# A change to a kernel

A Trainium2 kernel in Tile. Each change is traced through the code before it is run; then its result is given, and at the end why.

## The inputs

From the reference program:

~~~python
kernel_name = 'mk_seq_postln_d2_jaxref_r4_35d30b'
~~~

The reference program's inputs, by name, type and shape:

~~~text
L0_attn_hidden_states: float32 [2, 1024, 512]
L0_attn_W_in: float32 [512, 2096]
L0_attn_conv_w: float32 [1056, 4]
L0_attn_conv_b: float32 [1056]
L0_attn_A_log: float32 [16]
L0_attn_D_skip: float32 [16]
L0_attn_dt_bias: float32 [16]
L0_attn_norm_w: float32 [1024]
L0_attn_W_out: float32 [1024, 512]
L0_ffn_weight: float32 [512, 512]
L0_ffn_scale: float32 [512]
L1_attn_w_y: float32 [512, 512]
L1_attn_b_y: float32 [512]
L1_attn_w_x: float32 [512, 512]
L1_attn_b_x: float32 [512]
L1_attn_conv_w: float32 [4, 512]
L1_attn_conv_b: float32 [512]
L1_attn_a_param: float32 [512]
L1_attn_w_ig: float32 [512, 512]
L1_attn_b_ig: float32 [512]
L1_attn_w_ag: float32 [512, 512]
L1_attn_b_ag: float32 [512]
L1_attn_w_out: float32 [512, 512]
L1_attn_b_out: float32 [512]
L1_ffn_gate_w: int32 [2048, 512]
L1_ffn_gate_scale: float32 [2048]
L1_ffn_up_w: int32 [2048, 512]
L1_ffn_up_scale: float32 [2048]
L1_ffn_down_w: int32 [512, 2048]
L1_ffn_down_scale: float32 [512]
~~~

## The kernel

This version passes the check below.

~~~python
import itertools
from contextlib import ExitStack
import concourse.bass as bass
import concourse.tile as tile
from concourse import mybir
from concourse.masks import make_identity
from concourse._compat import with_exitstack
F32 = mybir.dt.float32
F32R = mybir.dt.float32r
I32 = mybir.dt.int32
AF = mybir.ActivationFunctionType
ALU = mybir.AluOpType
PSUM = bass.MemoryType.PSUM
P = 128
TB = 512
NJ = TB // P
D = 512
NK = D // P
DI = 1024
NX = DI // P
NS = 16
NH = 16
HD = 64
FF = 2048
NF = FF // P
LN_EPS = 1e-5
LOG_FLOOR = -1.0e4
EXP_MAX = 88.72283
@with_exitstack
def model_kernel(ctx: ExitStack, tc: tile.TileContext, t: dict, out: bass.AP):
    nc = tc.nc
    ctx.enter_context(nc.allow_non_contiguous_dma(reason="small parameter columns"))
    BATCH, SEQ, _ = t["L0_attn_hidden_states"].shape
    NBLK = BATCH * SEQ // TB
    BPS = SEQ // TB
    xin = t["L0_attn_hidden_states"].rearrange("b (k j p) d -> (b k) p j d", p=P, j=NJ)
    xout = out.rearrange("b (k j p) d -> (b k) p j d", p=P, j=NJ)
    x_mid = tc.dram_tile([NBLK, P, NJ, D], F32, name="x_mid")
    cp = ctx.enter_context(tc.tile_pool(name="const", bufs=1))
    sp = ctx.enter_context(tc.tile_pool(name="small", bufs=2))
    ps = ctx.enter_context(tc.tile_pool(name="ps", bufs=8, space=PSUM))
    def bank(name):
        return ps.tile([P, 512], F32, tag="mm", name=name)
    first_layer, before_last = ExitStack(), ExitStack()
    op = first_layer.enter_context(tc.tile_pool(name="outer", bufs=1, side="right"))
    mp = before_last.enter_context(tc.tile_pool(name="mamba", bufs=1))
    IN_DIM = t["L0_attn_W_in"].shape[1]
    w_in = mp.tile([P, NK, IN_DIM], F32, tag="w_in", name="w_in")
    L = mp.tile([P, NH, TB], F32, tag="L", name="L")
    def tokens():
        return op.tile([P, NJ, D], F32, tag="x", name="x", bufs=3)
    X = [tokens() for _ in range(3)]
    w_in_src = t["L0_attn_W_in"].rearrange("(k p) c -> p k c", p=P)
    nc.sync.dma_start(X[0][:, 0:2], xin[0][:, 0:2])
    nc.scalar.dma_start(w_in[:, :, 2 * DI : IN_DIM], w_in_src[:, :, 2 * DI : IN_DIM])
    nc.sync.dma_start(X[0][:, 2:NJ], xin[0][:, 2:NJ])
    nc.sync.dma_start(w_in[:, :, DI : 2 * DI], w_in_src[:, :, DI : 2 * DI])
    def column(name, n, pool=cp, dma=nc.scalar):
        c = pool.tile([P, n], F32, tag=name, name=name)
        dma.dma_start(c, t[name].rearrange("(m p) -> p m", p=P))
        return c
    def row(name, n, pool=cp, dma=nc.scalar, tag=None):
        r = pool.tile([P, n], F32, tag=tag or name, name=name)
        dma.dma_start(r, t[name].partition_broadcast(P))
        return r
    dtb = row("L0_attn_dt_bias", NH)
    alog = row("L0_attn_A_log", NH)
    cw_src, cb_src = t["L0_attn_conv_w"], t["L0_attn_conv_b"]
    NBC = 2 * NS
    cwr = cp.tile([NBC, 4], F32, tag="cwr", name="cwr")
    nc.scalar.dma_start(cwr, cw_src[DI : DI + NBC])
    cbr = cp.tile([NBC, 1], F32, tag="cbr", name="cbr")
    nc.scalar.dma_start(cbr, cb_src[DI : DI + NBC].rearrange("(p o) -> p o", o=1))
    nc.sync.dma_start(w_in[:, :, 0:DI], w_in_src[:, :, 0:DI])
    taps = L[:NX, 0, :].rearrange("m (p k) -> m p k", k=4)
    nc.scalar.dma_start(taps, cw_src[0:DI].rearrange("(m p) k -> m p k", p=P))
    vecs = L[: 2 * NX, 1, :P]
    nc.scalar.dma_start(vecs[0:NX], cb_src[0:DI].rearrange("(m p) -> m p", p=P))
    nc.scalar.dma_start(vecs[NX:], t["L0_attn_norm_w"].rearrange("(m p) -> m p", p=P))
    skips = row("L0_attn_D_skip", NH)
    nc.sync.dma_start(X[1], xin[1])
    w_out = op.tile([P, NX, D], F32, tag="w_out", name="w_out")
    nc.sync.dma_start(w_out, t["L0_attn_W_out"].rearrange("(m p) o -> p m o", p=P))
    nc.sync.dma_start(X[2], xin[2])
    ident = cp.tile([P, P], F32, tag="ident", name="ident")
    make_identity(nc, ident)
    ones = cp.tile([P, 1], F32, tag="ones", name="ones")
    nc.gpsimd.memset(ones, 1.0)
    eps = cp.tile([P, 1], F32, tag="eps", name="eps")
    nc.gpsimd.memset(eps, LN_EPS)
    id4 = cp.tile([P, NJ, P], mybir.dt.bfloat16, tag="id4", name="id4")
    nc.vector.tensor_copy(id4, ident.unsqueeze(1).to_broadcast([P, NJ, P]))
    NR = 48
    pick = cp.tile([NR, NH], F32R, tag="pick", name="pick")
    nc.vector.tensor_tensor(pick, ident[:NR, 0:NH], ident[:NR, 32 : 32 + NH], ALU.add)
    pickn = cp.tile([NR, NH, NS], F32R, tag="pickn", name="pickn")
    nc.vector.tensor_copy(
        pickn, pick.bitcast(F32).unsqueeze(2).to_broadcast([NR, NH, NS])
    )
    pickc = cp.tile([NBC, 8, NS], F32, tag="pickc", name="pickc")
    nc.vector.tensor_copy(pickc, ident[:NBC, NS:NBC].unsqueeze(1).to_broadcast([NBC, 8, NS]))
    same = cp.tile([P, 2, HD], F32, tag="same", name="same")
    nc.vector.tensor_reduce(
        same[:, :, 0:1], ident.rearrange("p (r hh n) -> p hh r n", r=4, hh=2),
        axis=mybir.AxisListType.XY, op=ALU.add,
    )
    nc.vector.tensor_copy(same[:, :, 1:HD], same[:, :, 0:1].to_broadcast([P, 2, HD - 1]))
    def columns_of_layer():
        pw = bank("pw")
        for k in range(4):
            nc.tensor.transpose(
                pw[:, k * NX : (k + 1) * NX], taps[:, :, k : k + 1].rearrange("m p o -> m (p o)"),
                ident[:NX, :NX],
            )
        nc.tensor.transpose(pw[:, 4 * NX : 6 * NX], vecs, ident[: 2 * NX, : 2 * NX])
        cols = cp.tile([P, 6, NX], F32, tag="cols", name="cols")
        nc.scalar.copy(cols, pw[:, : 6 * NX].rearrange("p (a m) -> p a m", m=NX))
        dskip = cp.tile([P, NX], F32, tag="dskip", name="dskip")
        for hh in range(2):
            nc.gpsimd.tensor_copy(
                dskip[hh * HD : (hh + 1) * HD, :],
                skips[hh * HD : (hh + 1) * HD].rearrange("p (m two) -> p two m", two=2)[:, hh],
            )
        cwx = cols[:, 0:4, :].rearrange("p k m -> p m k")
        return cwx, cols[:, 4, :], cols[:, 5, :], dskip
    early = bank("early")
    for _ in range(14):
        nc.tensor.matmul(early[:, :P], ident, ident, start=True, stop=True)
    def exponents():
        endless = cp.tile([P, NH], F32, tag="endless", name="endless")
        nc.vector.tensor_scalar(endless, alog, EXP_MAX, LOG_FLOOR, ALU.is_gt, ALU.mult)
        rootA = cp.tile([P, NH], F32, tag="rootA", name="rootA")
        nc.vector.tensor_scalar(rootA, alog, EXP_MAX, None, ALU.is_le)
        nc.vector.tensor_tensor(rootA, rootA, alog, ALU.mult)
        nc.scalar.activation(rootA, rootA, AF.Exp, scale=0.5)
        rootN = cp.tile([P, NH], F32, tag="rootN", name="rootN")
        nc.vector.tensor_scalar(rootN, rootA, -1.0, None, ALU.mult)
        return endless, rootA, rootN
    def softplus(o, z, n):
        def tmp(k):
            return sp.tile([P, n], F32, tag=f"sp{k}", name=f"sp{k}", bufs=1)
        e, r, s, s2, p = (tmp(k) for k in range(5))
        nc.vector.scalar_tensor_tensor(e, z, -1.0, z, ALU.mult, ALU.min)
        nc.scalar.activation(e, e, AF.Exp)
        nc.vector.tensor_scalar(r, e, 2.0, None, ALU.add)
        nc.vector.reciprocal(r, r)
        nc.vector.tensor_tensor(s, e, r, ALU.mult)
        nc.vector.tensor_tensor(s2, s, s, ALU.mult)
        nc.vector.tensor_scalar(p, s2, 1.0 / 15.0, None, ALU.mult)
        for d in (13, 11, 9, 7, 5, 3):
            nc.vector.scalar_tensor_tensor(p, p, 1.0 / d, s2, ALU.add, ALU.mult)
        nc.vector.scalar_tensor_tensor(p, p, 1.0, s, ALU.add, ALU.mult)
        nc.vector.tensor_scalar(r, z, 0.0, None, ALU.max)
        nc.vector.scalar_tensor_tensor(o, p, 2.0, r, ALU.mult, ALU.add)
    def transposed(pool, b, X, tags=("xT",), split=False, bufs=1, by_act=False):
        pieces = [
            pool.tile([P, NK, TB], F32R if split else F32, tag=tag, name=f"{tag}{b}", bufs=bufs)
            for tag in tags
        ]
        xT = pieces[0]
        for k in range(NK):
            pt = bank("pt")
            for j in range(NJ):
                nc.tensor.transpose(
                    pt[:, j * P : (j + 1) * P], X[b][:, j, k * P : (k + 1) * P], ident
                )
            if split:
                nc.scalar.copy(xT[:, k, :], pt)
                nc.vector.tensor_tensor(
                    pieces[1][:, k, :], pt, xT[:, k, :].bitcast(F32), ALU.subtract
                )
            elif k % 2 or by_act:
                nc.scalar.copy(xT[:, k, :], pt)
            else:
                nc.vector.tensor_copy(xT[:, k, :], pt)
        return pieces
    def layernorm(x, n=NJ, engine=nc.vector):
        mv = sp.tile([P, NJ, 2], F32, tag="mv", name="mv")
        for j in range(n):
            st = sp.tile([P, 6], F32, tag="st", name="st", bufs=4)
            nc.vector.bn_stats(st, x[:, j, :])
            nc.vector.bn_aggr(mv[:, j, :], st)
        rs = sp.tile([P, NJ, 1], F32, tag="rs", name="rs")
        nc.scalar.activation(rs[:, :n], mv[:, :n, 1:2], AF.Sqrt, bias=eps)
        nc.vector.reciprocal(rs[:, :n], rs[:, :n])
        for j in range(n):
            engine.tensor_scalar(
                x[:, j, :], x[:, j, :], mv[:, j, 0:1], rs[:, j, :], ALU.subtract, ALU.mult
            )
    def causal_conv(acc, xpad, w):
        for k in range(3):
            nc.vector.scalar_tensor_tensor(
                acc, xpad[:, k : k + TB], w[:, k : k + 1], acc, ALU.mult, ALU.add
            )
    def weave(main, fill, plan, rest=True):
        for i, _ in enumerate(main):
            for _ in range(plan[i] if i < len(plan) else 0):
                next(fill, None)
        for _ in fill if rest else ():
            pass
    def alternate(a, b):
        for step in a:
            yield step
            yield next(a, None)
            yield next(b, None)
        yield from b
    carry = mp.tile([P, NX + 1, 3], F32, tag="carry", name="carry")
    a2 = mp.tile([P, NJ, NR], F32, tag="a2", name="a2")
    nc.vector.memset(a2, 0.0)
    zeros = mp.tile([P, 1], F32, tag="zeros", name="zeros")
    nc.vector.memset(zeros, 0.0)
    def tmp(name):
        return mp.tile([P, TB], F32, tag="tmp", name=name, bufs=6)
    def convolved(pm, n, b, row, w, bias, dst, xpad):
        started(pm, n, b, row, w, bias, dst, xpad)()
    def started(pm, n, b, row, w, bias, dst, xpad):
        if b % BPS == 0:
            nc.gpsimd.memset(xpad[:n, 0:3], 0.0)
        else:
            nc.gpsimd.tensor_copy(xpad[:n, 0:3], carry[:n, row, :])
        acc = tmp("acc")
        nc.scalar.activation(acc[:n, :], pm[:n, :], AF.Identity, bias=bias, scale=w[:, 3:4])
        if b % BPS < BPS - 1:
            nc.gpsimd.tensor_copy(carry[:n, row, :], xpad[:n, TB : TB + 3])
        def rest():
            causal_conv(acc[:n, :], xpad[:n, :], w)
            nc.scalar.activation(dst, acc[:n, :], AF.Silu)
        return rest
    def in_proj(xT, lo, n, name):
        pm = bank(name)
        for k in range(NK):
            nc.tensor.matmul(
                pm[:n, :], w_in[:, k, lo : lo + n], xT[:, k, :],
                start=(k == 0), stop=(k == NK - 1),
            )
        return pm
    def pieces(x):
        r = mp.tile([NR, TB], F32R, tag="rows", name="rows", bufs=2)
        nc.scalar.copy(r, x)
        nc.vector.tensor_tensor(r[32:NR], x[32:NR], r[32:NR].bitcast(F32), ALU.subtract)
        return r
    def head(b, st):
        if b >= 3:
            X.append(tokens())
            nc.sync.dma_start(X[b], xin[b])
        xT = st["xT"] = transposed(mp, b, X, bufs=2, by_act=b > 0)[0]
        pm = bank("pbc")
        half = TB // 2
        for k in range(NK):
            for i in range(2):
                nc.tensor.matmul(
                    pm[i * 64 : i * 64 + NR, :half], w_in[:, k, 2 * DI : IN_DIM],
                    xT[:, k, i * half : (i + 1) * half], start=(k == 0), stop=(k == NK - 1),
                )
        rows = mp.tile([P, 3 + TB], F32, tag="xpad", name="rpad", bufs=3)
        for i in range(2):
            nc.scalar.copy(
                rows[:NR, 3 + i * half : 3 + (i + 1) * half], pm[i * 64 : i * 64 + NR, :half]
            )
        BC = st["BC"] = mp.tile([NBC, TB], F32, tag="BC", name="BC")
        def mix():
            convolved(rows[:, 3:], NBC, b, NX, cwr, cbr, BC, rows)
        if b:
            mix()
        yield
        z = sp.tile([P, NJ, NH], F32, tag="z", name="z")
        dt = st["dt"] = sp.tile([P, NJ, NH], F32, tag="dt", name="dt")
        a = sp.tile([P, NJ, NH], F32, tag="a", name="a")
        pdt = bank("pdt")
        for j in range(NJ):
            nc.tensor.transpose(
                pdt[:, j * NH : (j + 1) * NH], rows[32:NR, 3 + j * P : 3 + (j + 1) * P],
                ident[32:NR, 32:NR],
            )
        nc.vector.tensor_tensor(
            z, pdt[:, : NJ * NH].rearrange("p (j h) -> p j h", h=NH),
            dtb.unsqueeze(1).to_broadcast([P, NJ, NH]), ALU.add,
        )
        softplus(dt.rearrange("p j h -> p (j h)"), z.rearrange("p j h -> p (j h)"), NJ * NH)
        nc.vector.tensor_tensor(a, dt, rootA.unsqueeze(1).to_broadcast([P, NJ, NH]), ALU.mult)
        nc.vector.scalar_tensor_tensor(
            a, a, 1.0e18, rootN.unsqueeze(1).to_broadcast([P, NJ, NH]), ALU.min, ALU.mult
        )
        nc.vector.tensor_tensor(a, a, endless.unsqueeze(1).to_broadcast([P, NJ, NH]), ALU.min)
        for lo in (0, 32):
            nc.vector.tensor_scalar(a2[:, :, lo : lo + NH], a, LOG_FLOOR, None, ALU.max)
        yield
        pa = bank("pa")
        for j in range(NJ):
            nc.tensor.transpose(pa[:NR, j * P : (j + 1) * P], a2[:, j, :], ident)
        dA, cum = tmp("dA")[:NR], tmp("cum")[:NR]
        r = st["r"] = mp.tile([NR, TB], F32R, tag="rows", name="rows", bufs=2)
        nc.scalar.activation(dA, pa[:NR, :], AF.Exp)
        nc.scalar.copy(r, dA)
        if b == 0:
            yield
        nc.vector.tensor_tensor(r[32:NR], dA[32:NR], r[32:NR].bitcast(F32), ALU.subtract)
        nc.vector.memset(r.bitcast(F32).rearrange("r (j t) -> r j t", t=P)[:, :, 0:1], 0.0)
        if b == 0:
            mix()
            yield
        for j in range(NJ):
            w = slice(j * P, (j + 1) * P)
            nc.vector.tensor_tensor_scan(
                cum[:, w], dA[:, w], zeros[:NR].to_broadcast([NR, P]), 1.0, ALU.mult, ALU.add
            )
        st["rc"] = pieces(cum)
        yield
    def parts(b, st):
        xT, BC = st["xT"], st["BC"]
        xc = st["xc"] = op.tile([P, NX, TB], F32, tag="xc", name="xc", bufs=2)
        def inner(m):
            px = in_proj(xT, DI + m * P, P, "px")
            xpad = mp.tile([P, 3 + TB], F32, tag="xpad", name="xpad", bufs=3)
            nc.scalar.copy(xpad[:, 3:], px)
            return started(px, P, b, m, cwx[:, m, :], cbx[:, m : m + 1], xc[:, m, :], xpad)
        def crows():
            pc = bank("pc")
            nc.tensor.matmul(pc, pickc.rearrange("r h n -> r (h n)"), BC, start=True, stop=True)
            st["CT"] = tmp("CT")
            nc.scalar.copy(st["CT"], pc)
        def grams():
            pgm = bank("pgm")
            pbt = bank("pbt")
            for j in range(NJ):
                s = slice(j * P, (j + 1) * P)
                nc.tensor.matmul(pgm[:, s], BC[:NS, s], st["CT"][:NS, s], start=True, stop=True)
                nc.tensor.transpose(pbt[:, j * NS : (j + 1) * NS], BC[:NS, s], ident[:NS, :NS])
            st["gm"] = mp.tile([P, TB], F32, tag="gm", name="gm")
            nc.scalar.copy(st["gm"], pgm)
            st["bt"] = sp.tile([P, NJ, NS], F32, tag="bt", name="bt", bufs=1)
            nc.vector.tensor_copy(
                st["bt"], pbt[:, : NJ * NS].rearrange("p (j n) -> p j n", n=NS)
            )
        def spans():
            cdec = st["cdec"] = mp.tile([P, 2, TB], F32, tag="cdec", name="cdec")
            over = st["over"] = sp.tile([P, 2, NJ], F32, tag="over", name="over")
            for q in range(2):
                pe = bank("pe")
                nc.tensor.matmul(
                    pe, pickn[:, 8 * q : 8 * q + 8, :].rearrange("r h n -> r (h n)"), st["rc"],
                    start=True, stop=True,
                )
                nc.vector.tensor_tensor(cdec[:, q, :], pe, st["CT"], ALU.mult)
                nc.vector.tensor_copy(
                    over[:, q, :].unsqueeze(2),
                    pe.rearrange("p (j t) -> p j t", t=P)[:, :, P - 1 : P],
                )
        def scans(h0):
            for h in range(h0, h0 + 4):
                pl = bank("pl")
                nc.tensor.matmul(
                    pl, pick[:, h : h + 1].to_broadcast([NR, P]), st["r"], start=True, stop=True
                )
                nc.vector.tensor_tensor_scan(
                    L[:, h, :], pl, id4.rearrange("p j t -> p (j t)"), 0.0, ALU.mult, ALU.add
                )
        def weigh(h0):
            w = slice(h0, h0 + 4)
            if "bdec" not in st:
                st["bdec"] = mp.tile([P, NJ, NH, NS], F32, tag="bdec", name="bdec")
            ends = L[:, w, :].rearrange("p h (j t) -> p j h t", t=P)[:, :, :, P - 1 : P]
            nc.vector.tensor_tensor(
                st["bdec"][:, :, w, :], ends.to_broadcast([P, NJ, 4, NS]),
                st["bt"].unsqueeze(2).to_broadcast([P, NJ, 4, NS]), ALU.mult,
            )
            for h in range(h0, h0 + 4):
                nc.gpsimd.tensor_tensor(L[:, h, :], L[:, h, :], st["gm"], ALU.mult)
        return inner, crows, grams, spans, scans, weigh
    def project(b, st):
        inner, crows, grams, spans, scans, weigh = parts(b, st)
        inner(0)()
        crows()
        yield
        inner(1)()
        yield
        grams()
        inner(2)()
        yield
        spans()
        for m in range(3, NX):
            inner(m)()
            if m < 7:
                scans(4 * m - 12)
                weigh(4 * m - 12)
            yield
        st["dtx"] = by_token(st, 0)
        yield
    def opening(st, own, g, coming):
        inner, crows, grams, spans, scans, weigh = parts(0, st)
        first = inner(0)
        later = [inner(1)]
        next(own)
        first()
        next(own)
        later.append(inner(2))
        scans(0)
        later.append(inner(3))
        next(own)
        crows()
        later.pop(0)()
        later.append(inner(4))
        grams()
        spans()
        weigh(0)
        later.pop(0)()
        scans(4)
        weigh(4)
        later.append(inner(5))
        next(g)
        later.pop(0)()
        scans(8)
        weigh(8)
        later.append(inner(6))
        next(coming)
        later.pop(0)()
        scans(12)
        weigh(12)
        later.append(inner(7))
        for conv in later:
            next(g)
            conv()
        st["dtx"] = by_token(st, 0)
    def by_token(st, c):
        dt, xc = st["dt"], st["xc"]
        s = slice(c * P, (c + 1) * P)
        dtx = []
        for q in range(2):
            w = slice(4 * q, 4 * q + 4)
            pt = bank("pxt")
            for i in range(4):
                nc.tensor.transpose(pt[:, i * P : (i + 1) * P], xc[:, 4 * q + i, s], ident)
            dtx.append(mp.tile([P, 8, HD], F32, tag="dtx", name="dtx", bufs=4))
            nc.vector.tensor_tensor(
                dtx[q], pt.rearrange("p (h d) -> p h d", d=HD),
                dt[:, c, 8 * q : 8 * q + 8].unsqueeze(2).to_broadcast([P, 8, HD]), ALU.mult,
            )
            nc.gpsimd.tensor_tensor(
                xc[:, w, s], xc[:, w, s], dskip[:, w].unsqueeze(2).to_broadcast([P, 4, P]),
                ALU.mult,
            )
        return dtx
    def recur(b, H, st):
        cdec, over, bdec, xc, dtx = (st[n] for n in ("cdec", "over", "bdec", "xc", "dtx"))
        for c in range(NJ):
            s = slice(c * P, (c + 1) * P)
            first = b % BPS == 0 and c == 0
            pys = [bank(f"py{i}")[:, : 2 * P].rearrange("p (q t) -> p q t", q=2) for i in range(4)]
            if not first:
                for q in range(2):
                    for i in range(4):
                        w = slice(32 * i, 32 * i + 32)
                        nc.tensor.matmul(
                            pys[i][:, q, :], H[w, q, :], cdec[w, q, s], start=(q == 0), stop=False,
                            skip_group_check=True,
                        )
            for i in range(4):
                for q in range(2):
                    for hh in range(2):
                        h = 8 * q + 2 * i + hh
                        nc.tensor.matmul(
                            pys[i][hh * HD : (hh + 1) * HD, q, :], dtx[q][:, 2 * i + hh, :],
                            L[:, h, s], start=(first and q == 0), stop=(q == 1),
                            skip_group_check=True,
                        )
            if b % BPS < BPS - 1 or c < NJ - 1:
                pst = bank("pst")
                for q in range(2):
                    for i in range(4):
                        h = 8 * q + 2 * i
                        nc.tensor.matmul(
                            pst[32 * i : 32 * i + 32, q * P : (q + 1) * P],
                            bdec[:, c, h : h + 2, :].rearrange("p h n -> p (h n)"),
                            dtx[q][:, 2 * i : 2 * i + 2, :].rearrange("p h d -> p (h d)"),
                            start=True, stop=True, tile_position=(0, 32 * i),
                        )
                Hn = mp.tile([P, 2, P], F32, tag="H", name="H", bufs=2)
                nc.vector.tensor_tensor(
                    Hn, pst[:, : 2 * P].rearrange("p (q d) -> p q d", q=2),
                    same.rearrange("p h d -> p (h d)").unsqueeze(1).to_broadcast([P, 2, P]),
                    ALU.mult,
                )
                if not first:
                    for q in range(2):
                        nc.vector.scalar_tensor_tensor(
                            Hn[:, q, :], H[:, q, :], over[:, q, c : c + 1], Hn[:, q, :],
                            ALU.mult, ALU.add,
                        )
                H = Hn
            for i in range(4):
                y = xc.rearrange("p (q i) t -> p q i t", q=2)[:, :, i, s]
                nc.vector.tensor_tensor(y, y, pys[i], ALU.add)
            if c + 1 < NJ:
                dtx = by_token(st, c + 1)
            yield
        st["H"] = H
    def gates(b, st):
        g = st["g"] = op.tile([P, NX, TB], F32, tag="xc", name="g", bufs=2)
        for m in range(NX):
            pm = in_proj(st["xT"], m * P, P, "pg")
            nc.scalar.activation(g[:, m, :], pm, AF.Silu)
            yield
    def gate(b, st):
        xc, g = st["xc"], st["g"]
        sums = op.tile([P, TB], F32, tag="sums", name="sums")
        for m in range(NX):
            nc.vector.tensor_tensor(xc[:, m, :], xc[:, m, :], g[:, m, :], ALU.mult)
            sq = sums if m == 0 else tmp("sq")
            nc.scalar.activation(sq, xc[:, m, :], AF.Square)
            if m:
                nc.gpsimd.tensor_tensor(sums, sums, sq, ALU.add)
        st["sums"] = sums
    def conclude(b, st):
        xc, sums = st["xc"], st["sums"]
        rms = sp.tile([P, NJ], F32, tag="rms", name="rms")
        for j in range(NJ):
            po = bank("po")
            for m in range(NX):
                nc.tensor.matmul(
                    po, xc[:, m, j * P : (j + 1) * P], w_out[:, m, :],
                    start=(m == 0), stop=(m == NX - 1),
                )
                if m == NX // 2 - 1:
                    yield
            if j == 0:
                pss = bank("pss")
                for i in range(NJ):
                    nc.tensor.matmul(
                        pss[:, i : i + 1], sums[:, i * P : (i + 1) * P], ones,
                        start=True, stop=True,
                    )
                nc.scalar.activation(rms, pss[:, :NJ], AF.Sqrt, bias=eps, scale=1.0 / DI)
                nc.vector.reciprocal(rms, rms)
            nc.vector.scalar_tensor_tensor(
                X[b][:, j, :], po, rms[:, j : j + 1], X[b][:, j, :], ALU.mult, ALU.add
            )
            yield
        layernorm(X[b])
        nc.sync.dma_start(x_mid[b], X[b])
    H, before, st = None, None, {}
    ahead = head(0, st)
    next(ahead)
    endless, rootA, rootN = exponents()
    next(ahead)
    cwx, cbx, normw, dskip = columns_of_layer()
    for b in range(NBLK):
        g, coming = gates(b, st), {}
        if b:
            fill, plan = conclude(b - 1, before), (0, 0, 2, 0, 2, 0, 2, 1, 1)
            ahead = head(b + 1, coming) if b + 1 < NBLK else iter(())
            weave(project(b, st), fill, plan, rest=False)
            weave(recur(b, H, st), alternate(itertools.chain(fill, g), ahead), (3,) * NJ)
        else:
            own, ahead = ahead, head(1, coming)
            opening(st, own, g, ahead)
            turns = (ahead, g, g, ahead, g, g)
            weave(recur(b, H, st), (next(steps, None) for steps in turns), (2, 2, 1, 1))
            for m in range(NX):
                nc.gpsimd.tensor_scalar(
                    w_out[:, m, :], w_out[:, m, :], normw[:, m : m + 1], 1.0, ALU.mult, ALU.mult
                )
        H = st["H"]
        gate(b, st)
        before, st = st, coming
    before_last.close()
    last = (conclude(NBLK - 1, before), first_layer.close)
    xp = ctx.enter_context(tc.tile_pool(name="x", bufs=1, reuse_waits="tile"))
    Y = [xp.tile([P, NJ, D], F32, tag=f"x{i}", name=f"x{i}") for i in range(NBLK)]
    c1 = ctx.enter_context(tc.tile_pool(name="const1", bufs=1, reuse_waits="tile"))
    w_sources = {
        name: t[f"L1_attn_{name}"].rearrange("(k p) o -> p k o", p=P)
        for name in ("w_x", "w_y", "w_ig", "w_ag", "w_out")
    }
    w_f0_source = t["L0_ffn_weight"].rearrange("(k p) o -> p k o", p=P)
    par = {}
    def parameters():
        par["by"] = column("L1_attn_b_y", NK, c1, nc.sync)
        par["bx"] = column("L1_attn_b_x", NK, c1, nc.sync)
        cw1 = par["cw1"] = c1.tile([P, NK, 4], F32, tag="cw1", name="cw1")
        for k in range(4):
            nc.sync.dma_start(cw1[:, :, k], t["L1_attn_conv_w"][k].rearrange("(m p) -> p m", p=P))
        par["cb1"] = column("L1_attn_conv_b", NK, c1, nc.sync)
        apar = column("L1_attn_a_param", NK, c1, nc.sync)
        par["big"] = column("L1_attn_b_ig", NK, c1, nc.sync)
        par["bag"] = column("L1_attn_b_ag", NK, c1, nc.sync)
        par["gs"] = column("L1_ffn_gate_scale", NF, c1, nc.sync)
        par["us"] = column("L1_ffn_up_scale", NF, c1, nc.sync)
        spos = par["spos"] = c1.tile([P, NK], F32, tag="spos", name="spos")
        softplus(spos, apar, NK)
        nc.vector.tensor_scalar(spos, spos, 8.0, None, ALU.mult)
        sneg = par["sneg"] = c1.tile([P, NK], F32, tag="sneg", name="sneg")
        nc.vector.tensor_scalar(sneg, spos, -1.0, None, ALU.mult)
    GW = 512
    NG = FF // GW
    GK = GW // P
    odd = c1.tile([P, NK + 3 * NG * NK], F32, tag="odd", name="odd")
    verdict = []
    def later_layers(exact, last=None):
        suffix = "" if exact else "g"
        WT = F32R if exact else F32
        X = Y
        opened = ExitStack()
        ep = opened.enter_context(
            tc.tile_pool(name="early" + suffix, bufs=1, reuse_waits="tile")
        )
        wp = opened.enter_context(tc.tile_pool(name="w" + suffix, bufs=1, reuse_waits="tile"))
        w_f0 = ep.tile([P, NK, D], F32, tag="wF", name="w_f0" + suffix)
        nc.sync.dma_start(w_f0, w_f0_source)
        for b in range(2):
            nc.sync.dma_start(X[b], x_mid[b])
        w1 = wp.tile([P, 5, NK, D], F32, tag="wA", name="w1" + suffix)
        f0s = par["f0s"] = row("L0_ffn_scale", D, c1, nc.sync, "scale")
        for i, name in enumerate(("w_x", "w_y")):
            nc.sync.dma_start(w1[:, i], w_sources[name])
        nc.sync.dma_start(X[2], x_mid[2])
        if exact:
            parameters()
        f0s, by, bx, cw1, cb1, big, bag, gs, us, spos, sneg = (
            par[n] for n in ("f0s", "by", "bx", "cw1", "cb1", "big", "bag", "gs", "us",
                             "spos", "sneg")
        )
        sources = {
            "wg": t["L1_ffn_gate_w"].rearrange("(k p) (g c) -> g p k c", p=P, c=GW),
            "wu": t["L1_ffn_up_w"].rearrange("(k p) (g c) -> g p k c", p=P, c=GW),
            "wd": t["L1_ffn_down_w"].rearrange("(g k p) o -> g p k o", p=P, k=GK),
        }
        def load_integers(w, which, g):
            for half in range(2):
                st = ep.tile([P, 2, GW], I32, tag="st", name="st" + suffix, bufs=2)
                nc.sync.dma_start(st, sources[which][g, :, 2 * half : 2 * half + 2, :])
                for q in range(2):
                    k = 2 * half + q
                    nc.gpsimd.tensor_scalar(w[:, k, :], st[:, q, :], 1.0, -128.0, ALU.mult, ALU.add)
                    if exact:
                        junk = ep.tile([P, GW], mybir.dt.bfloat16, tag="junk", name="junkw")
                        i = NK + ("wg", "wu", "wd").index(which) * NG * NK + g * NK + k
                        nc.vector.scalar_tensor_tensor(
                            junk, st[:, q, :], -128.0, w[:, k, :].bitcast(F32),
                            ALU.add, ALU.not_equal, accum_out=odd[:, i : i + 1],
                        )
        def weights(pool, which, g):
            w = pool.tile([P, NK, GW], WT, tag=f"{which}{g}", name=f"{which}{g}{suffix}")
            load_integers(w, which, g)
            return w
        if exact:
            wf = ep.tile([P, NK, D], F32R, tag="wg0", name="wfr")
            for k in range(NK):
                nc.vector.tensor_copy(wf[:, k, :], w_f0[:, k, :])
                junk = ep.tile([P, GW], mybir.dt.bfloat16, tag="junk", name="junkf")
                nc.vector.scalar_tensor_tensor(
                    junk, w_f0[:, k, :], 1.0, wf[:, k, :].bitcast(F32),
                    ALU.mult, ALU.not_equal, accum_out=odd[:, k : k + 1],
                )
        else:
            wf = ep.tile([P, NK, D], F32, tag="wg0", name="wfg")
            nc.vector.tensor_copy(wf, w_f0)
        def by_channel(b, X, pieces):
            for k in range(NK):
                pt = bank("pt")
                for j in range(NJ):
                    nc.tensor.transpose(
                        pt[:, j * P : (j + 1) * P], X[b][:, j, k * P : (k + 1) * P], ident
                    )
                nc.scalar.copy(pieces[0][:, k, :], pt)
                if exact:
                    nc.vector.tensor_tensor(
                        pieces[1][:, k, :], pt, pieces[0][:, k, :].bitcast(F32), ALU.subtract
                    )
        def linear(b):
            xT = transposed(ep, b, X, tags=("wu0", "wd0") if exact else ("wu0",), split=exact)
            yield
            o = ep.tile([P, NJ, D], F32, tag="wF", name="o" + suffix)
            ssq = sp.tile([P, NJ], F32, tag="ssq", name="ssq")
            for j in range(NJ):
                po = bank("po")
                for k in range(NK):
                    for x in xT:
                        nc.tensor.matmul(
                            po, x[:, k, j * P : (j + 1) * P], wf[:, k, :],
                            start=(k == 0 and x is xT[0]), stop=(k == NK - 1 and x is xT[-1]),
                        )
                nc.vector.tensor_tensor(o[:, j, :], po, f0s, ALU.mult)
                junk = ep.tile([P, GW], mybir.dt.bfloat16, tag="junk", name="junk2")
                nc.scalar.activation(junk, o[:, j, :], AF.Square, accum_out=ssq[:, j : j + 1])
                if j % 2:
                    yield
            norm = sp.tile([P, NJ], F32, tag="norm", name="norm")
            nc.scalar.activation(norm, ssq, AF.Sqrt)
            v = sp.tile([P, NJ], F32, tag="v", name="v")
            nc.vector.tensor_scalar(v, norm, 1e-7, None, ALU.max)
            f = sp.tile([P, NJ], F32, tag="f", name="f")
            nc.scalar.activation(f, v, AF.Tanh)
            nc.vector.tensor_scalar(v, v, 1e-7, None, ALU.add)
            nc.vector.reciprocal(v, v)
            nc.vector.tensor_tensor(f, f, v, ALU.mult)
            nc.vector.tensor_tensor(norm, norm, f, ALU.mult)
            nc.vector.tensor_scalar(norm, norm, 1e-7, None, ALU.max)
            nc.vector.reciprocal(norm, norm)
            nc.vector.tensor_scalar(norm, norm, 0.99, 1.0, ALU.mult, ALU.min)
            nc.vector.tensor_tensor(f, f, norm, ALU.mult)
            for j in range(NJ):
                nc.vector.scalar_tensor_tensor(
                    X[b][:, j, :], o[:, j, :], f[:, j : j + 1], X[b][:, j, :],
                    ALU.mult, ALU.add,
                )
            layernorm(X[b], engine=nc.gpsimd)
            yield
        if last:
            steps, free = last
            weave(steps, itertools.chain(linear(0), linear(1)), (0, 1, 0, 2, 0, 1, 0, 2, 1))
            free()
        else:
            for _ in itertools.chain(linear(0), linear(1)):
                pass
        nc.sync.dma_start(X[3], x_mid[3])
        for i, name in ((2, "w_ig"), (3, "w_ag"), (4, "w_out")):
            nc.sync.dma_start(w1[:, i], w_sources[name])
        with tc.tile_pool(name="rec" + suffix, bufs=1, side="right", reuse_waits="tile") as rp:
            carry = rp.tile([P, NK, 3], F32, tag="carry", name="carry1")
            last_h = rp.tile([P, NK], F32, tag="last", name="last")
            def product(i, m, rhs):
                pm = bank("p1")
                for k in range(NK):
                    nc.tensor.matmul(
                        pm, w1[:, i, k, m * P : (m + 1) * P], rhs[:, k, :],
                        start=(k == 0), stop=(k == NK - 1),
                    )
                return pm
            def branches(b, st):
                xT = transposed(rp, b, X, by_act=True)[0]
                yield
                cv = st["cv"] = rp.tile([P, NK, TB], F32, tag="cv", name="cv", bufs=2)
                y = st["y"] = rp.tile([P, NK, TB], F32, tag="y", name="y", bufs=2)
                for m in range(NK):
                    pm = product(0, m, xT)
                    xpad = rp.tile([P, 3 + TB], F32, tag="xpad", name="xpad1", bufs=2)
                    if b % BPS == 0:
                        nc.gpsimd.memset(xpad[:, 0:3], 0.0)
                    else:
                        nc.gpsimd.tensor_copy(xpad[:, 0:3], carry[:, m, :])
                    nc.scalar.activation(xpad[:, 3:], pm, AF.Identity, bias=bx[:, m : m + 1])
                    if b % BPS < BPS - 1:
                        nc.gpsimd.tensor_copy(carry[:, m, :], xpad[:, TB : TB + 3])
                    nc.vector.tensor_scalar(
                        cv[:, m, :], xpad[:, 3:], cw1[:, m, 3:4], cb1[:, m : m + 1],
                        ALU.mult, ALU.add,
                    )
                    causal_conv(cv[:, m, :], xpad, cw1[:, m, :])
                    yield
                for m in range(NK):
                    pm = product(1, m, xT)
                    nc.scalar.activation(y[:, m, :], pm, AF.Gelu, bias=by[:, m : m + 1])
                    yield
            def recurrence(b, cv, y, coming):
                first = b % BPS == 0
                gx = rp.tile([P, NK, TB], F32, tag="gx", name="gx")
                ga = rp.tile([P, NK, TB], F32, tag="ga", name="ga")
                al = rp.tile([P, NK, TB], F32, tag="al", name="al")
                for m in range(NK):
                    pm = product(2, m, cv)
                    nc.scalar.activation(gx[:, m, :], pm, AF.Sigmoid, bias=big[:, m : m + 1])
                    nc.gpsimd.tensor_tensor(gx[:, m, :], gx[:, m, :], cv[:, m, :], ALU.mult)
                next(coming, None)
                for m in range(NK):
                    pm = product(3, m, cv)
                    nc.scalar.activation(ga[:, m, :], pm, AF.Sigmoid, bias=bag[:, m : m + 1])
                for m in range(NK):
                    nc.scalar.activation(al[:, m, :], ga[:, m, :], AF.Exp, scale=sneg[:, m : m + 1])
                    nc.scalar.activation(
                        ga[:, m, :], ga[:, m, :], AF.Tanh, scale=spos[:, m : m + 1]
                    )
                    a2 = rp.tile([P, TB], F32, tag="t2", name="a2", bufs=4)
                    nc.gpsimd.tensor_tensor(a2, al[:, m, :], al[:, m, :], ALU.mult)
                    nc.vector.scalar_tensor_tensor(
                        ga[:, m, :], a2, 1.0, ga[:, m, :], ALU.add, ALU.mult
                    )
                for m in range(NK):
                    nc.scalar.activation(ga[:, m, :], ga[:, m, :], AF.Sqrt)
                    if first:
                        nc.vector.memset(ga[:, m, 0:1], 1.0)
                        nc.vector.memset(al[:, m, 0:1], 0.0)
                    nc.vector.tensor_tensor(gx[:, m, :], gx[:, m, :], ga[:, m, :], ALU.mult)
                    hs = rp.tile([P, TB], F32, tag="t2", name="hs", bufs=4)
                    nc.vector.tensor_tensor_scan(
                        hs, al[:, m, :], gx[:, m, :], 0.0 if first else last_h[:, m : m + 1],
                        ALU.mult, ALU.add,
                    )
                    if b % BPS < BPS - 1:
                        nc.vector.tensor_copy(last_h[:, m : m + 1], hs[:, TB - 1 : TB])
                    nc.vector.tensor_tensor(y[:, m, :], y[:, m, :], hs, ALU.mult)
            def project_back(b, y):
                for j in range(NJ):
                    po = bank("po")
                    for k in range(NK):
                        nc.tensor.matmul(
                            po, y[:, k, j * P : (j + 1) * P], w1[:, 4, k, :],
                            start=(k == 0), stop=(k == NK - 1),
                        )
                    r = rp.tile([P, D], F32, tag="t2", name="r1", bufs=4)
                    nc.vector.tensor_tensor(r, po, bout, ALU.add)
                    nc.gpsimd.tensor_tensor(X[b][:, j, :], X[b][:, j, :], r, ALU.add)
                layernorm(X[b])
            st = {}
            weave(branches(0, st), itertools.chain(linear(2), linear(3)), (1,) * 8)
            bout = row("L1_attn_b_out", D, c1, nc.sync, "scale")
            wg, wu, wd = ([weights(ep, which, 0)] for which in ("wg", "wu", "wd"))
            ys = []
            for b in range(NBLK):
                ys.append(st["y"])
                coming = branches(b + 1, st) if b + 1 < NBLK else iter(())
                recurrence(b, st["cv"], ys[b], coming)
                if b:
                    project_back(b - 1, ys[b - 1])
                for _ in coming:
                    pass
            pieces = [
                ep.tile([P, NK, TB], WT, tag=tag, name=f"{tag}_{suffix}")
                for tag in (("wF", "lo") if exact else ("wF",))
            ]
            by_channel(0, X, pieces)
            project_back(NBLK - 1, ys[-1])
            dsc = row("L1_ffn_down_scale", D, c1, nc.sync, "scale")
        with tc.tile_pool(name="ffn" + suffix, bufs=1, side="right", reuse_waits="tile") as fp:
            wA = wp.tile([P, 3 * NK * D], WT, tag="wA", name="wd" + suffix)
            NX4 = NK * TB
            for g in range(1, NG):
                wg.append(weights(fp, "wg", g))
                wu.append(weights(fp, "wu", g))
                w = wA[:, (g - 1) * NX4 : g * NX4].rearrange("p (k c) -> p k c", c=GW)
                load_integers(w, "wd", g)
                wd.append(w)
            def hidden(m):
                g, cols = m // GK, slice(m % GK * P, m % GK * P + P)
                pgu = []
                for w in (wg, wu):
                    pm = bank("pgu")
                    for k in range(NK):
                        for x in pieces:
                            nc.tensor.matmul(
                                pm, w[g][:, k, cols], x[:, k, :],
                                start=(k == 0 and x is pieces[0]),
                                stop=(k == NK - 1 and x is pieces[-1]),
                            )
                    pgu.append(pm)
                sg = fp.tile([P, TB], F32, tag="sg", name="sg", bufs=2)
                nc.scalar.activation(sg, pgu[0], AF.Silu, scale=gs[:, m : m + 1])
                h = fp.tile([P, TB], F32, tag="h", name="h", bufs=2 if exact else 3)
                nc.vector.scalar_tensor_tensor(
                    h, pgu[1], us[:, m : m + 1], sg, ALU.mult, ALU.mult
                )
                if not exact:
                    return [h]
                hh = fp.tile([P, TB], F32R, tag="hh", name="hh", bufs=4)
                nc.scalar.copy(hh, h)
                hl = fp.tile([P, TB], F32R, tag="hl", name="hl", bufs=4)
                nc.vector.tensor_tensor(hl, h, hh.bitcast(F32), ALU.subtract)
                return [hh, hl]
            def down(m, h, po, tokens):
                for j in tokens:
                    for x in h:
                        nc.tensor.matmul(
                            po[j], x[:, j * P : (j + 1) * P], wd[m // GK][:, m % GK, :],
                            start=(m == 0 and x is h[0]), stop=(m == NF - 1 and x is h[-1]),
                        )
            ready = [hidden(0)]
            for b in range(NBLK):
                final = b + 1 == NBLK
                po = [bank(f"po{j}") for j in range(NJ)]
                tail = 4 if final and exact else 2
                for m in range(NF - tail):
                    ready.append(hidden(m + 1))
                    down(m, ready.pop(0), po, range(NJ))
                for m in range(NF - tail + 1, NF):
                    ready.append(hidden(m))
                if not final:
                    down(NF - 2, ready.pop(0), po, range(NJ))
                    by_channel(b + 1, X, pieces)
                    down(NF - 1, ready.pop(0), po, range(NJ))
                    ready.append(hidden(0))
                for j in range(NJ):
                    if final:
                        if j == 0:
                            for i in range(2):
                                for m in range(NF - tail, NF - 1):
                                    down(m, ready[m - NF + tail], po, (i,))
                        for m in range(NF - 1 if j < 2 else NF - tail, NF):
                            down(m, ready[m - NF + tail], po, (j,))
                    r = fp.tile([P, D], F32, tag="r", name="r2", bufs=2)
                    nc.vector.tensor_tensor(r, po[j], dsc, ALU.mult)
                    (nc.vector if final and j > 1 else nc.gpsimd).tensor_tensor(
                        X[b][:, j, :], X[b][:, j, :], r, ALU.add
                    )
                    if final:
                        layernorm(X[b][:, j : j + 1, :], 1)
                        nc.sync.dma_start(xout[b][:, j, :], X[b][:, j, :])
                if not final:
                    layernorm(X[b])
                    nc.sync.dma_start(xout[b], X[b])
                if exact and b == 1:
                    count = sp.tile([P, 1], F32, tag="count", name="count")
                    nc.vector.reduce_sum(count, odd, axis=mybir.AxisListType.X)
                    pc = bank("pc")
                    nc.tensor.matmul(pc[:1, :1], count, ones, start=True, stop=True)
                    flag = sp.tile([1, 1], I32, tag="flag", name="flag")
                    nc.vector.tensor_scalar(flag, pc[:1, :1], 1.0, None, ALU.min)
                    verdict.append(nc.values_load(flag[:1, :1], min_val=0, max_val=1))
        opened.close()
    later_layers(True, last)
    with tc.If(verdict[0] != 0):
        later_layers(False)
_INS = [
    "L0_attn_hidden_states", "L0_attn_W_in", "L0_attn_conv_w", "L0_attn_conv_b", "L0_attn_A_log",
    "L0_attn_D_skip", "L0_attn_dt_bias", "L0_attn_norm_w", "L0_attn_W_out", "L0_ffn_weight",
    "L0_ffn_scale", "L1_attn_w_y", "L1_attn_b_y", "L1_attn_w_x", "L1_attn_b_x", "L1_attn_conv_w",
    "L1_attn_conv_b", "L1_attn_a_param", "L1_attn_w_ig", "L1_attn_b_ig", "L1_attn_w_ag",
    "L1_attn_b_ag", "L1_attn_w_out", "L1_attn_b_out", "L1_ffn_gate_w", "L1_ffn_gate_scale",
    "L1_ffn_up_w", "L1_ffn_up_scale", "L1_ffn_down_w", "L1_ffn_down_scale",
]
_TRANSPOSED = ("L1_ffn_gate_w", "L1_ffn_up_w", "L1_ffn_down_w")
def kernel(**inputs):
    import numpy as _np
    import concourse.bacc as _bacc
    import concourse.tile as _tile
    from concourse import mybir as _mybir
    from concourse.bass_utils import run_bass_kernel_spmd as _run
    nc = _bacc.Bacc("TRN2", target_bir_lowering=False, num_devices=1)
    arrays, aps = {}, {}
    for name in _INS:
        a = _np.asarray(inputs[name])
        a = _np.ascontiguousarray(a.T if name in _TRANSPOSED else a)
        arrays[f"in_{name}_dram"] = a
        aps[name] = nc.dram_tensor(
            f"in_{name}_dram", a.shape, _mybir.dt.from_np(a.dtype), kind="ExternalInput"
        ).ap()
    shape = _np.asarray(inputs["L0_attn_hidden_states"]).shape
    out = nc.dram_tensor("out_0_dram", shape, _mybir.dt.float32, kind="ExternalOutput").ap()
    with _tile.TileContext(nc) as tc:
        model_kernel(tc, aps, out)
    r = _run(nc, [arrays], core_ids=[0])
    return r.results[0]["out_0_dram"]
~~~

## The check

Each version is built for the chip and then run in the instruction-level simulator with its race detector on. The run must end, and the outputs must be finite and agree with the reference within bounds. A version can fail by a data race, a semaphore race, a deadlock, NaN or inf, wrong values, a read of memory that it has not written, or a refusal by the build. The simulator fills memory that was never written with NaN and refuses most reads of bytes that still belong to an earlier tile. Tile gives a tile its slot at its first write; tiles of one tag take their slots in the order in which the code first writes them, while other ready work may be reordered; a deadlock over slots is found when the kernel is built.

## Change 1, to the kernel above

~~~diff
--- before.py
+++ after.py
@@ -291,7 +291,7 @@
         dA, cum = tmp("dA")[:NR], tmp("cum")[:NR]
         r = st["r"] = mp.tile([NR, TB], F32R, tag="rows", name="rows", bufs=2)
         nc.scalar.activation(dA, pa[:NR, :], AF.Exp)
-        nc.scalar.copy(r, dA)
+        nc.scalar.activation(r, pa[:NR, :], AF.Exp)
         if b == 0:
             yield
         nc.vector.tensor_tensor(r[32:NR], dA[32:NR], r[32:NR].bitcast(F32), ALU.subtract)
@@ -304,6 +304,8 @@
             nc.vector.tensor_tensor_scan(
                 cum[:, w], dA[:, w], zeros[:NR].to_broadcast([NR, P]), 1.0, ALU.mult, ALU.add
             )
+        if b == 0:
+            yield
         st["rc"] = pieces(cum)
         yield
     def parts(b, st):
@@ -399,6 +401,7 @@
         next(own)
         crows()
         later.pop(0)()
+        next(own)
         later.append(inner(4))
         grams()
         spans()
@@ -412,14 +415,16 @@
         scans(8)
         weigh(8)
         later.append(inner(6))
+        later.pop(0)()
         next(coming)
-        later.pop(0)()
         scans(12)
         weigh(12)
+        later.pop(0)()
         later.append(inner(7))
         for conv in later:
             next(g)
             conv()
+        next(g)
         st["dtx"] = by_token(st, 0)
     def by_token(st, c):
         dt, xc = st["dt"], st["xc"]
@@ -539,9 +544,11 @@
         nc.sync.dma_start(x_mid[b], X[b])
     H, before, st = None, None, {}
     ahead = head(0, st)
-    next(ahead)
-    endless, rootA, rootN = exponents()
-    next(ahead)
+    vector_and_scalar = {mybir.EngineType.DVE, mybir.EngineType.Activation}
+    with tc.manual_schedule(engines=vector_and_scalar):
+        next(ahead)
+        endless, rootA, rootN = exponents()
+        next(ahead)
     cwx, cbx, normw, dskip = columns_of_layer()
     for b in range(NBLK):
         g, coming = gates(b, st), {}
@@ -552,13 +559,14 @@
             weave(recur(b, H, st), alternate(itertools.chain(fill, g), ahead), (3,) * NJ)
         else:
             own, ahead = ahead, head(1, coming)
-            opening(st, own, g, ahead)
+            with tc.manual_schedule(engines=vector_and_scalar):
+                opening(st, own, g, ahead)
             turns = (ahead, g, g, ahead, g, g)
             weave(recur(b, H, st), (next(steps, None) for steps in turns), (2, 2, 1, 1))
             for m in range(NX):
-                nc.gpsimd.tensor_scalar(
+                tc.keep_in_program_order(nc.gpsimd.tensor_scalar(
                     w_out[:, m, :], w_out[:, m, :], normw[:, m : m + 1], 1.0, ALU.mult, ALU.mult
-                )
+                ))
         H = st["H"]
         gate(b, st)
         before, st = st, coming
~~~

### Trace

1. The diff, hunk by hunk.
- `head`: `nc.scalar.copy(r, dA)` becomes `nc.scalar.activation(r, pa[:NR, :], AF.Exp)`. It touches `r` (tag `rows`, 2 slots, F32R) and bank `pa`.
- `head`: a second `if b == 0: yield` appears, between the `cum` scans and `st["rc"] = pieces(cum)`.
- `opening`: an added `next(own)` follows the pop after `crows()`.
- `opening`: one `later.pop(0)()` moves ahead of `next(coming)`, another pop is added before `inner(7)`, and a `next(g)` follows the final loop. These touch tags `xpad` (3 slots), `tmp` (6 slots) and `mm` (8 banks).
- Driver: the first two `next(ahead)` calls with `exponents()`, and later `opening`, run under `tc.manual_schedule` for DVE and Activation.
- Driver: the `w_out` scaling is wrapped in `tc.keep_in_program_order`.

2. Does the new `r` hold the same numbers? Formerly `dA = Exp(pa)` and `r` was `dA` rounded to F32R. Now `r` is the exponential of the same PSUM words, rounded on the write. The next line, `dA[32:NR] - r[32:NR].bitcast(F32)`, still forms the residual, so rows 0..15 carry the high part and rows 32..47 the low part. Rows 16..31 come from zeros in `a2`, giving 1, and `pick` has zeros there. The function, the input and the fp32 engine arithmetic match, so the pair still sums to `dA`.

3. Is the new operand legal? The output is 48 partitions x 512 in SBUF. ScalarE may read PSUM, and the source is one 2 KiB bank starting at partition 0. The old copy already produced F32R in the same tile from ScalarE. Both readers of `pa` sit on one engine, so the bank gets no cross-engine read pair from this edit; its release merely waits for two activations.

4. Count the yields of `head(0)`. They are Y1 after `rows`, Y2 after `a2`, Y3 after the exponentials, Y4 after `mix()`, Y5 after the scans (new), and Y6 after `pieces(cum)`. The driver takes Y1 and Y2. `opening` calls `next(own)` four times, for Y3, Y4, Y5 and Y6.
 - `scans(0)` follows Y4, where `r` already has its subtraction and memset.
 - `crows()` follows Y5 and reads `BC`, written at Y4.
 - `spans()` reads `st["rc"]`, set on the way to Y6, and the added `next(own)` stands before it.
 No key is missing. For `head(1)` neither `b == 0` yield fires, so there are three yields: one in `opening`, two in `turns`.

5. Count `later` and `g`. The list is [1]; then [1,2], [1,2,3]; pop 1; append 4 gives [2,3,4]; pop 2; append 5 gives [3,4,5]; pop 3; append 6 gives [4,5,6]; pop 4; `next(coming)`; pop 5; append 7 gives [6,7]. The loop runs conv 6 and conv 7. All eight convolutions run once, `first()` being conv 0. Gate steps are 1 + 2 + 1 = 4, where the old code had 1 + 3 = 4. Four more in `turns` make the eight gates before `gate(0)`. `by_token` comes after conv 7, so all of `xc` is written.

6. Do the three `xpad` slots survive fixed DVE and ACT order? First writes are rpad0, x0, x1, x2, x3, x4, x5, x6, rpad1, x7.
 - x2 replaces rpad0 or x0: `mix()` at Y4, the `pdt` transposes and `first()` precede it.
 - x3 replaces the other of the two: `first()` precedes.
 - x4 replaces x1: the pop after `crows()` precedes.
 - x5 and x6 replace x2 and x3, both popped earlier.
 - rpad1 replaces x4: the moved pop now precedes `next(coming)`.
 - x7 replaces x5: the added pop precedes.
 With the old order, rpad1 would have stood before conv 4 while x4, x5 and x6 held every slot. In the new order each slot's last reader precedes its next owner.

7. The six `tmp` slots. Owners in first-write order are acc0, acc1, dA, the `mix` acc, acc2, acc3, cum, CT. When cum is first written, acc1, dA, acc2 and acc3 are live, making five. dA ends with the scans. CT is then written with acc1, acc2, acc3 and cum live, again five.
 Could CT be tied to acc1's slot, whose `Silu` comes after the CT copy on ACT? A strict rotation would do that, but Tile allocates from a pool of free slots, and the slots of the `mix` acc and dA are free by then. Later, acc4, acc5, acc6 and CT make at most four, plus the short-lived acc of `head(1)`'s `mix`. Six suffices.

8. Single-slot tiles and banks. `BC` of block 1 is first written in `next(coming)`; block 0's `BC` readers, `crows` and `grams`, come earlier. The second `xT` has its own slot of two. `rows` is refilled only in `turns`, after all `scans`. `gm`, `bt`, `cdec` and `bdec` are each made once in `opening`. Each `mm` bank is drained by consumers in the same helper call, and at most four (`pys`) plus `pst` and `pxt` are held outside, in `recur`. Eight banks leave room even with DVE and ACT in code order, since first writes of the tag follow code order too.

9. Can the ordered regions form a cycle with unordered engines? `columns_of_layer()` lies between the regions; its `cols` copy depends on PE transposes, which read `ident` and tiles loaded by DMAs. `inner(0)` needs `cwx` and `cbx`, both from earlier code. The GpSimd halo memsets follow the ACT copy into `xpad` in code and depend on nothing later. Every edge found points backward in code.

10. The `w_out` wrapper. The scaling reads `normw` and loaded weights, and block 0's `conclude`, run later, reads the result. Holding it at its code position adds only backward edges. The definitions of `manual_schedule` and `keep_in_program_order` are not printed; no printed line contradicts the calls.

11. Weighing. No semaphore or manual wait is added, so data ordering stays with Tile's tracking. The riskiest new access is rpad1's first write under fixed engine order, closed by the `later.pop(0)()` now directly before `next(coming)`; CT's slot is second, closed by the free pool. The forecast is a pass, with the remaining doubt on the two scheduling calls and a slot deadlock found at build time.

Verdict before the run: it passes the check (chance of passing: 83 in 100).

### Result

The version passed the check.

## Why change 1 passed

A near version deadlocked:

~~~text
DeadlockException: Deadlock detected!
Tile x_1961 (needed by I-1962, InstDMACopy from kernel.py::245) is waiting for a slot of tag 'x' (without tag= or offset=, a tile's tag is its name) of pool 'outer' (bufs=3); all of that tag's slots are held by x_75, x_76, x_77.
Tile rpad_479 (needed by I-483, InstTensorCopy from kernel.py::220) is waiting for a slot of tag 'xpad' of pool 'mamba' (bufs=3); all of that tag's slots are held by xpad_338, xpad_400, xpad_439.
Tile pg_542 (needed by I-543, InstMatmult from kernel.py::232) is waiting for a slot of tag 'mm' of pool 'ps' (bufs=8); all of that tag's slots are held by pbc_470, pg_522, pg_532, pl_494, pl_497, pl_500, pl_503, px_511.
[cut]
~~~

From that version to this one:

~~~diff
--- before.py
+++ after.py
@@ -416,12 +416,14 @@
         weigh(8)
         later.append(inner(6))
+        later.pop(0)()
         next(coming)
-        later.pop(0)()
         scans(12)
         weigh(12)
+        later.pop(0)()
         later.append(inner(7))
         for conv in later:
             next(g)
             conv()
+        next(g)
         st["dtx"] = by_token(st, 0)
     def by_token(st, c):
~~~

The riskiest place was `rpad` of block 1 taking one of the three `xpad` slots inside `opening`, where DVE and Activation keep code order.

In the near version `next(coming)` stood before the pop of conv 4, so `later` was [4, 5, 6] and those three `xpad` tiles filled the tag. `head(1)` runs `mix()` before its first yield, so DVE's `causal_conv` on `rpad` stood ahead of conv 4's `causal_conv`, whose reads must end before a slot frees. `rpad` waited for conv 4, and conv 4 waited behind `rpad`. The message says so: `rpad_479` waits for `xpad`, held by `xpad_338, xpad_400, xpad_439` (likely convs 4, 5 and 6). `pbc_470` is still held, as it would be: the copies into `rpad` drain it. The waits of `x_1961` and `pg_542` are likely downstream.

Now `later.pop(0)()` precedes `next(coming)`, so conv 4 releases its slot first. The rule, from the code and the message: with an engine in code order, a tile's last reader must precede, on that engine, any instruction that waits for the tile that reuses its slot. In the kernel before the change the same order stood without `manual_schedule`, so ready work could be reordered and conv 4 could go first.

On a chip. No chip run of this version is shown, and a pass in the simulator leaves that open.

The trace in hindsight. Step 6 decided it: it names "x4, x5 and x6 held every slot" for the order that the near version's message then shows stuck. Step 7 names the wrong tiles, though not a wrong bound, in "acc4, acc5, acc6 and CT make at most four": the last reader of CT is `spans()`, before `inner(5)`, so CT coexists with acc2, acc3 and acc4; that peak is also four. Step 8 is false in "Each `mm` bank is drained by consumers in the same helper call": `early` has no reader, and `conclude` holds `po` across a `yield`. Neither touches the verdict. Step 4 says "neither `b == 0` yield" where the changed `head` has three such yields; its count of three yields for `head(1)` is right. Step 10 rested on unprinted scheduling calls; the pass settles that the builder accepts them here.

To carry over. When engines are put under `manual_schedule`, list each shared tag's first writes and last readers in code order, and check that, where all of the tag's slots are held, a generator step which takes a new slot comes after a last reader that frees one.
